# A change to a kernel

A Trainium2 kernel in raw Bass for eight cores. Each change is traced through the code before it is run; then its result is given, and at the end why.

## The inputs

From the reference program:

~~~python
kernel_name = 'mk_xattn_seq_d1_seqx_r8_f6de38'
~~~

The reference program's inputs, by name, type and shape, before any split over the cores:

~~~text
x: float32 [32, 56, 512]
ctx_4096: float32 [32, 1500, 512]
mask_BxS2_ik0: int32 [32, 1500]
L0_xattn_Wq: float32 [512, 512]
L0_xattn_bq: float32 [512]
L0_xattn_Wk: float32 [512, 512]
L0_xattn_bk: float32 [512]
L0_xattn_Wv: float32 [512, 512]
L0_xattn_bv: float32 [512]
L0_xattn_Wo: float32 [512, 512]
L0_xattn_bo: float32 [512]
L0_xattn_ln_g: float32 [512]
L0_xattn_ln_b: float32 [512]
~~~

## The kernel

This version passes the check below. Parts that the changes do not touch are left out, as marked.

~~~python
from contextlib import ExitStack
import concourse.bass as bass
from concourse import mybir
F32 = mybir.dt.float32
F32R = mybir.dt.float32r
I32 = mybir.dt.int32
ALU = mybir.AluOpType
ACT = mybir.ActivationFunctionType
AX = mybir.AxisListType
P = 128
B_ALL, L, S, D = 32, 56, 1500, 512
CORES = 8
B = B_ALL // CORES
NH, HD = 32, 16
KT = D // P
NG = 4
T = B * NG
SC = 125
NCH = S // SC
NP = 6
SP_ = S // NP
NQ = 3
SQ = S // NQ
NV = 3
NR = 3
DH = D // 2
NJ = 4
PW = 2 * L
HW = NJ * PW
NX = B * L
NT = 2
TR = NX // NT
SH = 4
NSH = NCH // SH
NPR = 6
KR = 96
EPS = 1e-5
MASKED = -3.0e38
FLOOR = -1.0e38
N_CONST = P + 4 + 3 * KT
def build_program(nc, ctxT, maskT, xT, x_rows, wqT, wkT, wvT, woT, constants, bo, ln_g, ln_b, out):
    with ExitStack() as ctx:
        def sb(name, shape, dt=F32):
            return ctx.enter_context(nc.sbuf_tensor(name + "_sb", shape, dt))
        def psum(name, shape):
            return ctx.enter_context(nc.psum_tensor(name, shape, F32))
        def sem(name):
            return ctx.enter_context(nc.semaphore(name))
        kk = sb("kk", [P, NJ, S], F32R)
        k_hi = sb("k_hi", [P, S], F32R)
        k_lo = sb("k_lo", [P, S], F32R)
        p_ring = sb("p_ring", [P, NPR, NCH, PW])
        v_sb = sb("v_sb", [P, NCH, D])
        q_nat = sb("q_nat", [P, 2, NG, B, L], F32R)
        q32 = sb("q32", [P, NG, NJ, L])
        qt = sb("qt", [P, 2, NJ, 2, L], F32R)
        p_sum = sb("p_sum", [P, 2, NJ, PW])
        m_raw = sb("m_raw", [P, 2])
        m3 = sb("m3", [P, 2, 3])
        o_rec = sb("o_rec", [P, PW])
        o_mul = sb("o_mul", [P, PW])
        o_even = sb("o_even", [P, L])
        att = sb("att", [P, NG, NX])
        ones = sb("ones", [P, 32])
        const_sb = sb("const", [P, N_CONST])
        ident = const_sb[:, 0:P]
        head_mask = const_sb[:, P:P + 2]
        even_mask, odd_mask = const_sb[:, P + 2:P + 3], const_sb[:, P + 3:P + 4]
# ... lines 69 to 82 left out
        with ExitStack() as pieces:
            raw = pieces.enter_context(nc.sbuf_tensor("raw_sb", [P, NR, KT, SP_], F32))
# ... lines 85 to 89 left out
        at = KT * NX
# ... lines 91 to 96 left out
        mask_i = v_flat[0:B, 6 * D:6 * D + S].bitcast(I32)
# ... lines 98 to 105 left out
        ps_rows = psum("ps_rows", [P, NQ, 512])
        ps_keys = [psum(f"ps_keys{i}", [P, 512]) for i in range(2)]
        ps_o = psum("ps_o", [P, 512])
# ... lines 109 to 114 left out
        consts_loaded = sem("consts_loaded")
        mask_loaded = sem("mask_loaded")
# ... lines 117 to 119 left out
        q32_loaded = sem("q32_loaded")
        wo_loaded = sem("wo_loaded")
        x_in = sem("x_in")
        ln_loaded = sem("ln_loaded")
        out_stored = sem("out_stored")
        consts_set = sem("consts_set")
        wk_hi_ready = sem("wk_hi_ready")
        wk_lo_ready = sem("wk_lo_ready")
        wv_hi_ready = sem("wv_hi_ready")
        wv_lo_ready = sem("wv_lo_ready")
        c_hi_ready = sem("c_hi_ready")
        c_lo_ready = sem("c_lo_ready")
        c_lo_ready_v = sem("c_lo_ready_v")
        qproj_done = sem("qproj_done")
        q_raw_ready = sem("q_raw_ready")
        q_hi_ready = sem("q_hi_ready")
        q_lo_ready = sem("q_lo_ready")
# ... lines 137 to 145 left out
        max_hi_ready = sem("max_hi_ready")
        max_ready = sem("max_ready")
        max_turned = sem("max_turned")
        max_row_ready = sem("max_row_ready")
        keys_done = sem("keys_done")
        exp_done = sem("exp_done")
        sum_ready = sem("sum_ready")
        pv_done = sem("pv_done")
# ... lines 154 to 164 left out
        nmean_ready = sem("nmean_ready")
        yn_ready = sem("yn_ready")
        yg_ready = sem("yg_ready")
        y_first_ready = sem("y_first_ready")
        y_last_ready = sem("y_last_ready")
        LAST = T - 1
        LO_V = (0, 3, 5)
        def low_split(b, i):
            if b == 0:
                if i in LO_V:
                    return c_lo_ready_v, LO_V.index(i) + 1
                return c_lo_ready, (1, 2, 4).index(i) + 1
            return c_lo_ready, 3 + (b - 1) * NP + i + 1
        def parts(t):
            if t == 0:
                return ("k", 0), ("v", 0), ("v", 1), ("k", 1), ("v", 2), ("k", 2)
            return ("k", 0), ("k", 1), ("k", 2), ("v", 0), ("v", 1), ("v", 2)
        def part_bank(t, kind, i):
            return (ps_k, ps_v)[parts(t).index((kind, i)) % 2]
        def bank_taken(t, kind, i):
            n = parts(t).index((kind, i))
            if n < 2 and t == 0:
                return None
            u, (was, j) = (t, parts(t)[n - 2]) if n >= 2 else (t - 1, parts(t - 1)[n + 4])
            return (k_lo_ready, u * NQ + j + 1) if was == "k" else (v_ready, u * NV + j + 1)
        block = ctx.enter_context(nc.Block())
        @block.sync
        def _(sp):
            def load_piece(b, i):
                if b or i >= NR:
                    before, j = divmod(b * NP + i - NR, NP)
                    sp.wait_ge(c_hi_ready, before * NP + j + 1)
                    sp.wait_ge(*low_split(before, j))
                sp.dma_start(raw[:, i % NR], ctxT[b, i]).then_inc(raw_loaded[i % NR], 16)
            def load_queries(b):
                if b:
                    sp.wait_ge(qt_ready, b * NG)
                for j in range(NJ):
                    for s, half in enumerate((0, 0, 1)):
                        sp.dma_start(q32[32 * s:32 * s + 32, :, j],
                                     q_nat[32 * j:32 * j + 32, half, :, b].bitcast(F32)).then_inc(q32_loaded, 16)
            def load_keys(t, j):
                sp.wait_ge(k_lo_ready, (t + 1) * NQ)
                if t:
                    sp.wait_ge(keys_done, ((t - 1) * NJ + j + 1) * NSH)
                if t % NG == 0 and t:
                    mask_row(t // NG, j)
                rows = slice(32 * j, 32 * j + 32)
                sp.dma_start(kk[0:32, j].bitcast(F32), k_hi[rows].bitcast(F32)).then_inc(kk_loaded[j], 16)
                sp.dma_start(kk[32:64, j].bitcast(F32), k_lo[rows].bitcast(F32)).then_inc(kk_loaded[j], 16)
                sp.dma_start(kk[64:96, j].bitcast(F32), k_hi[rows].bitcast(F32)).then_inc(kk_loaded[j], 16)
            def mask_row(b, j):
                sp.dma_start(kk[KR:KR + 1, j].bitcast(F32),
                             kk[100 + b:101 + b, 0].bitcast(F32)).then_inc(mask_row_loaded[j], 16)
            sp.dma_start(wk_raw[:, 0], wkT[:, 0]).then_inc(wk_loaded[0], 16)
            load_piece(0, 0)
            load_piece(0, 1)
            sp.dma_start(const_sb[:, :], constants).then_inc(consts_loaded, 16)
            sp.dma_start(wv_raw[:, 0], wvT[:, 0]).then_inc(wv_loaded[0], 16)
            load_piece(0, 2)
            load_piece(0, 3)
            sp.dma_start(x_raw, xT).then_inc(x_loaded, 16)
            sp.dma_start(wq_raw, wqT.rearrange("p (k n) -> p k n", k=KT)).then_inc(wq_loaded, 16)
            sp.dma_start(mask_i, maskT).then_inc(mask_loaded, 16)
            load_piece(0, 4)
            load_piece(0, 5)
            sp.dma_start(wk_raw[:, 1:NG], wkT[:, 1:NG]).then_inc(wk_loaded[1], 16)
            sp.dma_start(wv_raw[:, 1], wvT[:, 1]).then_inc(wv_loaded[1], 16)
            sp.wait_ge(mask_ready, 1)
            sp.wait_ge(consts_set, 1)
            sp.dma_start(kk[100:100 + B, 0].bitcast(F32), mask_bias).then_inc(mask_loaded, 16)
            for j in range(NJ):
                sp.dma_start(kk[KR:KR + 1, j].bitcast(F32), mask_bias[0:1]).then_inc(mask_row_loaded[j], 16)
            sp.wait_ge(q_lo_ready, NG)
            load_queries(0)
            sp.wait_ge(mask_loaded, 32)
            for j in range(NJ):
                load_keys(0, j)
            for i in range(NR):
                load_piece(1, i)
            for t in range(1, T):
                b, g = divmod(t, NG)
                if g == NG - 1 and b < B - 1:
                    load_queries(b + 1)
                    load_piece(b + 1, 3)
                    load_piece(b + 1, 4)
                load_keys(t, 0)
                load_keys(t, 1)
# ... lines 253 to 259 left out
                if t == (B - 1) * NG:
                    sp.wait_ge(c_hi_ready, B * NP)
                    sp.wait_ge(*low_split(B - 1, NP - 1))
                    sp.dma_start(wo_out[:, :, :], woT.rearrange("p (k n) -> p k n", k=KT)).then_inc(wo_loaded, 16)
                    sp.dma_start(bo_out[:, :], bo.partition_broadcast(P)).then_inc(wo_loaded, 16)
# ... lines 265 to 274 left out
        def _(pe):
            def project_q():
                pe.wait_ge(x_loaded, 16)
                pe.wait_ge(wq_loaded, 16)
                for g in range(NG):
                    for k in range(KT):
                        mm = nc.tensor.matmul(q_banks[g][:, 0:NX], wq_raw[:, k, g * P:(g + 1) * P],
                                              x_raw[:, k], start=(k == 0), stop=(k == KT - 1))
                    mm.then_inc(qproj_done, 1)
            def project_k(t, q, steps=range(KT)):
                b, g = divmod(t, NG)
                if steps[0] == 0:
                    if g == 0:
                        for i in (2 * q, 2 * q + 1):
                            pe.wait_ge(c_hi_ready, b * NP + i + 1)
                            pe.wait_ge(*low_split(b, i))
                    if q == 0 and t < 2:
                        pe.wait_ge(wk_lo_ready, t + 1)
                    if bank_taken(t, "k", q):
                        pe.wait_ge(*bank_taken(t, "k", q))
                bank = part_bank(t, "k", q)[:, 0:SQ]
                keys = slice(q * SQ, (q + 1) * SQ)
                for k in steps:
                    nc.tensor.matmul(bank, wk_hi[:, g, k], c_hi[:, k, keys], start=(k == 0), stop=False)
                    nc.tensor.matmul(bank, wk_hi[:, g, k], c_lo[:, k, keys], start=False, stop=False)
                    mm = nc.tensor.matmul(bank, wk_lo[:, g, k], c_hi[:, k, keys], start=False,
                                          stop=(k == KT - 1))
                if steps[-1] == KT - 1:
                    mm.then_inc(kproj_done, 1)
            def project_v(t, first, end):
                g = t % NG
                h = g // 2
                for step in range(first, end):
                    n, c, k = step // 8, step // 4 % 2, step % 4
                    if step % 8 == 0:
                        if t in (0, 2) and n == 0:
                            pe.wait_ge(wv_lo_ready, t // 2 + 1)
                        if bank_taken(t, "v", n):
                            pe.wait_ge(*bank_taken(t, "v", n))
                    at = ((g % 2) * 2 * NV + 2 * n + c) * SC
                    keys = slice(at, at + SC)
                    bank = part_bank(t, "v", n)[0:SC, c * DH:(c + 1) * DH]
                    hi, lo = c_hi[:, k, keys], c_lo[:, k, keys]
                    nc.tensor.matmul(bank, hi, wv_hi[:, h, k], start=(k == 0), stop=False)
                    nc.tensor.matmul(bank, hi, wv_lo[:, h, k], start=False, stop=False)
                    mm = nc.tensor.matmul(bank, lo, wv_hi[:, h, k], start=False, stop=(k == KT - 1))
                    if step % 8 == 7:
                        mm.then_inc(vproj_done, 1)
            def score_rows(u):
                t, j = divmod(u, NJ)
                pe.wait_ge(kk_loaded[j], 48 * (t + 1))
                pe.wait_ge(mask_row_loaded[j], 16 * (t // NG + 1))
                if j == 0:
                    pe.wait_ge(qt_ready, t + 1)
                if t == 0:
                    pe.wait_ge(q_raw_ready, NG)
                if u:
                    pe.wait_ge(max_row_ready, u)
                q = qt[0:KR + 1, t % 2, j].rearrange("p h l -> p (h l)")
                for c in range(NQ):
                    mm = nc.tensor.matmul(ps_rows[0:PW, c, 0:SQ], q, kk[0:KR + 1, j, c * SQ:(c + 1) * SQ],
                                          start=True, stop=True)
                mm.then_inc(rows_done, 1)
            def turn_max(u):
                pe.wait_ge(max_ready, u + 1)
                nc.tensor.matmul(ps_rows[KR:KR + 3, 0, 0:PW], m3[0:PW, u % 2], ident[0:PW, 0:PW],
                                 start=True, stop=True, skip_group_check=True).then_inc(max_turned, 1)
            def score_keys(u, i):
                t, j = divmod(u, NJ)
                n = u * NSH + i
                if i == 0:
                    pe.wait_ge(max_row_ready, u + 1)
                if n >= 2:
                    pe.wait_ge(exp_done, n - 1)
                q = qt[0:KR + 3, t % 2, j].rearrange("p h l -> p (h l)")
                for c in range(SH):
                    at = (i * SH + c) * SC
                    mm = nc.tensor.matmul(ps_keys[n % 2][0:SC, c * PW:(c + 1) * PW], kk[0:KR + 3, j, at:at + SC], q,
                                          start=True, stop=True)
                mm.then_inc(keys_done, 1)
            def times_v(t, heads=range(NJ)):
                g = t % NG
                pe.wait_ge(exp_done, (t * NJ + heads[-1] + 1) * NSH)
                if heads[0] == 0:
                    if t:
                        pe.wait_ge(mul_ready, t)
                    if g % 2 == 0:
                        pe.wait_ge(v_ready, (t + 2) * NV)
                    elif t == LAST:
                        pe.wait_ge(v_ready, T * NV)
                for c in range(NCH):
                    for j in heads:
                        at = g * P + 32 * j
                        nc.tensor.matmul(
                            ps_o[32 * j:32 * j + 32, 0:PW], v_sb[0:SC, c, at:at + 32],
                            p_ring[0:SC, (t * NJ + j) % NPR, c],
                            start=(c == 0), stop=(c == NCH - 1), skip_group_check=True)
            def denominators(t):
                pe.wait_ge(sum_ready, (t + 1) * NJ)
                for j in range(NJ):
                    mm = nc.tensor.matmul(
                        ps_o[32 * j:32 * j + 32, PW:2 * PW], ones[0:SC, 0:32],
                        p_sum[0:SC, t % 2, j], start=True, stop=True, skip_group_check=True)
                mm.then_inc(pv_done, 1)
            def out_product(i, g):
                if i == 0 and g == 0:
                    pe.wait_ge(wo_loaded, 32)
                    pe.wait_ge(v_ready, T * NV - 1)
                if i == 1 and g == 0:
                    pe.wait_ge(v_ready, T * NV)
                if i == 1:
                    pe.wait_ge(att_ready, T - NG + g + 1)
                mm = nc.tensor.matmul(out_banks[i][0:TR, :], att[:, g, i * TR:(i + 1) * TR],
                                      wo_out[:, g], start=(g == 0), stop=(g == NG - 1))
                if g == NG - 1:
                    mm.then_inc(out_done, 1)
            pe.wait_ge(consts_set, 1)
            pe.wait_ge(consts_loaded, 16)
            project_k(0, 0)
            project_v(0, 0, 16)
            project_k(0, 1)
            project_v(0, 16, 24)
            project_q()
            project_k(0, 2)
            project_k(1, 0)
            project_k(1, 1, range(0, 1))
            score_rows(0)
            project_k(1, 1, range(1, 4))
            project_k(1, 2, range(0, 1))
            turn_max(0)
            project_k(1, 2, range(1, 2))
            score_keys(0, 0)
            score_keys(0, 1)
            project_k(1, 2, range(2, 3))
            score_keys(0, 2)
            score_rows(1)
            project_k(1, 2, range(3, 4))
            project_v(1, 0, 5)
            turn_max(1)
            project_v(1, 5, 7)
            score_keys(1, 0)
            score_keys(1, 1)
            project_v(1, 7, 8)
            score_keys(1, 2)
            score_rows(2)
            project_v(1, 8, 14)
            turn_max(2)
            project_v(1, 14, 15)
            score_keys(2, 0)
            score_keys(2, 1)
            project_v(1, 15, 16)
            score_keys(2, 2)
            score_rows(3)
            project_v(1, 16, 22)
            turn_max(3)
            project_v(1, 22, 23)
            score_keys(3, 0)
            score_keys(3, 1)
            project_v(1, 23, 24)
            score_keys(3, 2)
            for t in range(2, LAST):
                u = (t - 1) * NJ
# ... lines 437 to 531 left out
            denominators(LAST - 1)
            turn_max(u + 2)
            out_product(1, 0)
            score_keys(u + 2, 0)
            score_keys(u + 2, 1)
            out_product(1, 1)
            score_keys(u + 2, 2)
            score_rows(u + 3)
            out_product(1, 2)
            times_v(LAST, range(0, 2))
            turn_max(u + 3)
            times_v(LAST, range(2, 3))
            score_keys(u + 3, 0)
            score_keys(u + 3, 1)
            score_keys(u + 3, 2)
            times_v(LAST, range(3, 4))
            denominators(LAST)
            out_product(1, 3)
        @block.scalar
        def _(act):
            def split_hi(b, i):
                act.wait_ge(raw_loaded[i % NR], (b * 2 + i // NR + 1) * 16)
                if b:
                    act.wait_ge(kproj_done, (b * NG - 1) * NQ + i // 2 + 1)
                    if i >= NV:
                        act.wait_ge(vproj_done, (b * NG - 1) * NV + i - NV + 1)
                nc.scalar.copy(c_hi[:, :, i * SP_:(i + 1) * SP_], raw[:, i % NR]).then_inc(c_hi_ready, 1)
            def evict_k_hi(t, q):
                g = t % NG
                act.wait_ge(kproj_done, t * NQ + q + 1)
                if t and q == 0:
                    for j in range(NJ):
                        act.wait_ge(kk_loaded[j], 48 * t)
                nc.scalar.activation(k_hi[:, q * SQ:(q + 1) * SQ], part_bank(t, "k", q)[:, 0:SQ], ACT.Identity,
                                     bias=bk_sb[:, g:g + 1]).then_inc(k_hi_ready, 1)
            def evict_v(t, n):
                g = t % NG
                act.wait_ge(vproj_done, t * NV + n + 1)
                if t >= NG and g % 2 == 0 and n == 0:
                    act.wait_ge(pv_done, t - 2)
                if t == 1 and n == 0:
                    act.wait_ge(mask_loaded, 32)
                    for j in range(NJ):
                        act.wait_ge(mask_row_loaded[j], 16)
                c = (g % 2) * 2 * NV + 2 * n
                half = slice((g // 2) * DH, (g // 2 + 1) * DH)
                nc.scalar.copy(v_sb[0:SC, c:c + 2, half], part_bank(t, "v", n)[0:SC, :].rearrange(
                    "p (c n) -> p c n", c=2)).then_inc(v_ready, 1)
            def evict_max(u):
                t, j = divmod(u, NJ)
                act.wait_ge(max_turned, u + 1)
                nc.scalar.copy(qt[KR:KR + 3, t % 2, j], ps_rows[KR:KR + 3, 0, 0:PW].rearrange(
                    "p (h l) -> p h l", h=2)).then_inc(max_row_ready, 1)
            def exps(u):
                t, j = divmod(u, NJ)
                if u >= NPR:
                    act.wait_ge(pv_done, (u - NPR) // NJ + 1)
                for i in range(NSH):
                    n = u * NSH + i
                    act.wait_ge(keys_done, n + 1)
                    nc.scalar.activation(p_ring[0:SC, u % NPR, i * SH:(i + 1) * SH],
                                         ps_keys[n % 2][0:SC, 0:SH * PW].rearrange("p (c n) -> p c n", c=SH),
                                         ACT.Exp).then_inc(exp_done, 1)
            def split_wk_hi(i):
                groups = (slice(0, 1), slice(1, NG))[i]
                act.wait_ge(wk_loaded[i], 16)
                nc.scalar.copy(wk_hi[:, groups], wk_raw[:, groups]).then_inc(wk_hi_ready, 1)
            def split_wv_hi(h):
                act.wait_ge(wv_loaded[h], 16)
                nc.scalar.copy(wv_hi[:, h], wv_raw[:, h]).then_inc(wv_hi_ready, 1)
            split_wk_hi(0)
            split_hi(0, 0)
            split_hi(0, 1)
            act.wait_ge(consts_loaded, 16)
            split_wv_hi(0)
            split_hi(0, 2)
            evict_k_hi(0, 0)
            split_hi(0, 3)
            evict_v(0, 0)
            evict_v(0, 1)
            evict_k_hi(0, 1)
            split_hi(0, 4)
            evict_v(0, 2)
            split_hi(0, 5)
            for g in range(NG):
                act.wait_ge(q_raw_ready, g + 1)
                nc.scalar.copy(q_nat[:, 0, g], q_raw[:, g].rearrange("p (b l) -> p b l", b=B)).then_inc(q_hi_ready, 1)
            split_wk_hi(1)
            evict_k_hi(0, 2)
            split_wv_hi(1)
            act.wait_ge(wk_lo_ready, 2)
            act.wait_ge(wv_lo_ready, 2)
            evict_k_hi(1, 0)
            evict_k_hi(1, 1)
            evict_max(0)
            exps(0)
            evict_k_hi(1, 2)
            evict_max(1)
            exps(1)
# ... lines 631 to 690 left out
            exps(u + 3)
            act.wait_ge(consts_set, 1)
            nc.scalar.activation(first_root[:, :], eps[:, :], ACT.Sqrt)
            def root(i):
                act.wait_ge(mv_ready, i + 1)
                nc.scalar.activation(std[0:TR, i:i + 1], mv[0:TR, i, 1:2], ACT.Sqrt,
                                     bias=eps[0:TR, :]).then_inc(std_ready, 1)
# ... lines 698 to 704 left out
        def _(dve):
            def split_lo(i):
                dve.wait_ge(c_hi_ready, i + 1)
                keys = slice(i * SP_, (i + 1) * SP_)
                nc.vector.tensor_tensor(c_lo[:, :, keys], raw[:, i % NR], c_hi[:, :, keys].bitcast(F32),
                                        ALU.subtract).then_inc(c_lo_ready_v, 1)
            def evict_k_lo(t, q):
                g = t % NG
                cols = slice(q * SQ, (q + 1) * SQ)
                dve.wait_ge(k_hi_ready, t * NQ + q + 1)
                nc.vector.scalar_tensor_tensor(
                    out=k_lo[:, cols], in0=part_bank(t, "k", q)[:, 0:SQ], scalar=bk_sb[:, g:g + 1],
                    in1=k_hi[:, cols].bitcast(F32), op0=ALU.add, op1=ALU.subtract).then_inc(k_lo_ready, 1)
            def row_max(u):
                m = m_raw[0:PW, u % 2:u % 2 + 1]
                hi = m3[0:PW, u % 2, 1:2]
                dve.wait_ge(rows_done, u + 1)
                nc.vector.tensor_reduce(m, ps_rows[0:PW, :, 0:SQ], AX.XY, ALU.max).then_inc(raw_max_ready, 1)
                dve.wait_ge(raw_max_ready, u + 1)
                nc.vector.tensor_scalar(hi.bitcast(F32R), m, FLOOR, None, ALU.max).then_inc(max_hi_ready, 1)
                dve.wait_ge(max_hi_ready, u + 1)
                nc.vector.scalar_tensor_tensor(out=m3[0:PW, u % 2, 2:3], in0=m, scalar=FLOOR, in1=hi,
                                               op0=ALU.max, op1=ALU.subtract).then_inc(max_ready, 1)
            def chunk_sum(u):
                t, j = divmod(u, NJ)
                dve.wait_ge(exp_done, (u + 1) * NSH)
                if t >= 2 and j == 0:
                    dve.wait_ge(pv_done, t - 1)
                nc.vector.tensor_reduce(p_sum[0:SC, t % 2, j], p_ring[0:SC, u % NPR].rearrange("p c n -> p n c"),
                                        AX.X, ALU.add).then_inc(sum_ready, 1)
            def normalise(t):
                b, g = divmod(t, NG)
                dve.wait_ge(pv_done, t + 1)
                nc.vector.reciprocal(o_rec[:, :], ps_o[:, PW:2 * PW]).then_inc(rec_ready, 1)
                dve.wait_ge(rec_ready, t + 1)
                nc.vector.tensor_tensor(o_mul[:, :], ps_o[:, 0:PW], o_rec[:, :], ALU.mult).then_inc(mul_ready, 1)
                dve.wait_ge(mul_ready, t + 1)
                nc.vector.tensor_scalar(o_even[:, :], o_mul[:, 0:L], even_mask, bv_sb[:, g:g + 1],
                                        ALU.mult, ALU.add).then_inc(even_ready, 1)
                dve.wait_ge(even_ready, t + 1)
                nc.vector.scalar_tensor_tensor(
                    out=att[:, g, b * L:(b + 1) * L], in0=o_mul[:, L:PW], scalar=odd_mask,
                    in1=o_even[:, :], op0=ALU.mult, op1=ALU.add).then_inc(att_ready, 1)
            def split_wk_lo(i):
                groups = (slice(0, 1), slice(1, NG))[i]
                dve.wait_ge(wk_hi_ready, i + 1)
                nc.vector.tensor_tensor(wk_lo[:, groups], wk_raw[:, groups], wk_hi[:, groups].bitcast(F32),
                                        ALU.subtract).then_inc(wk_lo_ready, 1)
            def split_wv_lo(h):
                dve.wait_ge(wv_hi_ready, h + 1)
                nc.vector.tensor_tensor(wv_lo[:, h], wv_raw[:, h], wv_hi[:, h].bitcast(F32),
                                        ALU.subtract).then_inc(wv_lo_ready, 1)
            nc.vector.memset(ones[:, :], 1.0)
            nc.vector.memset(eps[:, :], EPS)
            nc.vector.memset(m3[:, :, :], 1.0)
            nc.vector.memset(qt[KR:KR + 3, :, :, :, :].bitcast(F32), 1.0)
            nc.vector.memset(kk[KR:KR + 3, :, :].bitcast(F32), -1.0).then_inc(consts_set, 1)
            split_wk_lo(0)
            split_lo(0)
            split_wv_lo(0)
            dve.wait_ge(consts_loaded, 16)
            evict_k_lo(0, 0)
            split_lo(3)
            dve.wait_ge(mask_loaded, 16)
            nc.vector.tensor_scalar(mask_bias, mask_i, 0, MASKED, ALU.is_equal, ALU.mult).then_inc(mask_ready, 1)
            evict_k_lo(0, 1)
            for g in range(NG):
                dve.wait_ge(qproj_done, g + 1)
                nc.vector.tensor_scalar(q_raw[:, g], q_banks[g][:, 0:NX], bq_sb[:, g:g + 1], HD ** -0.5,
                                        ALU.add, ALU.mult).then_inc(q_raw_ready, 1)
            split_lo(5)
            for g in range(NG):
                dve.wait_ge(q_hi_ready, g + 1)
                nc.vector.tensor_tensor(q_nat[:, 1, g], q_raw[:, g].rearrange("p (b l) -> p b l", b=B),
                                        q_nat[:, 0, g].bitcast(F32), ALU.subtract).then_inc(q_lo_ready, 1)
            split_wk_lo(1)
            evict_k_lo(0, 2)
            split_wv_lo(1)
            evict_k_lo(1, 0)
            evict_k_lo(1, 1)
            row_max(0)
            row_max(1)
            evict_k_lo(1, 2)
            chunk_sum(0)
            row_max(2)
            chunk_sum(1)
# ... lines 791 to 818 left out
            def tile_sum(i):
                dve.wait_ge(out_done, i + 1)
                dve.wait_ge(xb_ready, 1)
                nc.vector.tensor_tensor(y[0:TR, i], out_banks[i][0:TR, :], y[0:TR, i], ALU.add).then_inc(y_ready, 1)
                dve.wait_ge(y_ready, i + 1)
                nc.vector.bn_stats(stats[0:TR, i], y[0:TR, i]).then_inc(stats_ready, 1)
                dve.wait_ge(stats_ready, i + 1)
                nc.vector.bn_aggr(mv[0:TR, i], stats[0:TR, i]).then_inc(mv_ready, 1)
            def root_inverse(i):
                dve.wait_ge(std_ready, i + 1)
                nc.vector.reciprocal(rstd[0:TR, i:i + 1], std[0:TR, i:i + 1]).then_inc(rstd_ready, 1)
            tile_sum(0)
            chunk_sum(u + 2)
            chunk_sum(u + 3)
            normalise(LAST)
            root_inverse(0)
            dve.wait_ge(rstd_ready, 1)
            nc.vector.scalar_tensor_tensor(
                out=nmean[0:TR, :], in0=mv[0:TR, 0, 0:1], scalar=-1.0, in1=rstd[0:TR, 0:1],
                op0=ALU.mult, op1=ALU.mult).then_inc(nmean_ready, 1)
            tile_sum(1)
            dve.wait_ge(ln_loaded, 32)
            dve.wait_ge(mv_ready, 2)
            nc.vector.scalar_tensor_tensor(
                out=y[0:TR, 1], in0=y[0:TR, 1], scalar=mv[0:TR, 1, 0:1], in1=g_out[0:TR, :],
                op0=ALU.subtract, op1=ALU.mult).then_inc(yg_ready, 1)
            root_inverse(1)
            dve.wait_ge(rstd_ready, 2)
            dve.wait_ge(yg_ready, 1)
            nc.vector.scalar_tensor_tensor(
                out=y[0:TR, 1], in0=y[0:TR, 1], scalar=rstd[0:TR, 1:2], in1=b_out[0:TR, :],
                op0=ALU.mult, op1=ALU.add).then_inc(y_last_ready, 1)
        @block.gpsimd
        def _(pool):
            def split_lo(b, i):
                pool.wait_ge(c_hi_ready, b * NP + i + 1)
                keys = slice(i * SP_, (i + 1) * SP_)
                nc.gpsimd.tensor_tensor(c_lo[:, :, keys], raw[:, i % NR], c_hi[:, :, keys].bitcast(F32),
                                        ALU.subtract).then_inc(c_lo_ready, 1)
            def query_blocks(t):
                b, g = divmod(t, NG)
                pool.wait_ge(q32_loaded, (b + 1) * 12 * 16)
                if t >= 2:
                    pool.wait_ge(keys_done, (t - 1) * NJ * NSH)
                nc.gpsimd.tensor_tensor(
                    qt[0:KR, t % 2], q32[0:KR, g].unsqueeze(2).to_broadcast([KR, NJ, 2, L]),
                    head_mask[0:KR].unsqueeze(1).unsqueeze(3).to_broadcast([KR, NJ, 2, L]),
                    ALU.mult).then_inc(qt_ready, 1)
            split_lo(0, 1)
            split_lo(0, 2)
            split_lo(0, 4)
            pool.wait_ge(consts_loaded, 16)
            query_blocks(0)
            for t in range(1, T):
                b, g = divmod(t, NG)
                if g == 0:
                    split_lo(b, 5)
                query_blocks(t)
                if g == NG - 1 and b < B - 1:
                    for i in range(NP - 1):
                        split_lo(b + 1, i)
            pool.wait_ge(wo_loaded, 32)
            pool.wait_ge(x_in, 16)
            nc.gpsimd.tensor_tensor(y[0:TR], y[0:TR], bo_out[0:TR, :].unsqueeze(1).to_broadcast([TR, NT, D]),
                                    ALU.add).then_inc(xb_ready, 1)
            pool.wait_ge(ln_loaded, 32)
            pool.wait_ge(yn_ready, 1)
            nc.gpsimd.tensor_tensor(y[0:TR, 0], y[0:TR, 0], g_out[0:TR, :], ALU.mult).then_inc(yn_ready, 1)
            pool.wait_ge(yn_ready, 2)
            nc.gpsimd.tensor_tensor(y[0:TR, 0], y[0:TR, 0], b_out[0:TR, :], ALU.add).then_inc(y_first_ready, 1)
def kernel(x, ctx_4096, mask_BxS2_ik0, L0_xattn_Wq, L0_xattn_bq, L0_xattn_Wk, L0_xattn_bk,
           L0_xattn_Wv, L0_xattn_bv, L0_xattn_Wo, L0_xattn_bo, L0_xattn_ln_g, L0_xattn_ln_b):
# ... lines 891 to 893 left out
    def c(a):
        return np.ascontiguousarray(a)
    def weight(w):
        return c(np.asarray(w).T.reshape(KT, P, D).transpose(1, 0, 2).reshape(P, KT * D))
    def column(v):
        return c(np.asarray(v).reshape(KT, P).T)
# ... lines 900 to 913 left out
    for core in range(CORES):
# ... lines 915 to 921 left out
    ap = {n: nc.dram_tensor(n, a.shape, mybir.dt.from_np(a.dtype), kind="ExternalInput").ap()
          for n, a in in_maps[0].items()}
    out = nc.dram_tensor("out", (NX, D), F32, kind="ExternalOutput").ap()
# ... lines 925 to 929 left out
~~~

## The check

Each version is built for the chip and then run in the instruction-level simulator with its race detector on. The run must end, and the outputs must be finite and agree with the reference within bounds. A version can fail by a data race, a semaphore race, a deadlock, NaN or inf, wrong values, a read of memory that it has not written, or a refusal by the build. The simulator fills memory that was never written with NaN and refuses most reads of bytes that still belong to an earlier tile.

## Change 1, to the kernel above

~~~diff
--- before.py
+++ after.py
@@ -56,7 +56,8 @@
         qt = sb("qt", [P, 2, NJ, 2, L], F32R)
         p_sum = sb("p_sum", [P, 2, NJ, PW])
         m_raw = sb("m_raw", [P, 2])
-        m3 = sb("m3", [P, 2, 3])
+        m3 = sb("m3", [P, 2, 3], F32R)
+        ident_r = sb("ident_r", [P, PW], F32R)
         o_rec = sb("o_rec", [P, PW])
         o_mul = sb("o_mul", [P, PW])
         o_even = sb("o_even", [P, L])
@@ -123,6 +124,8 @@
         ln_loaded = sem("ln_loaded")
         out_stored = sem("out_stored")
         consts_set = sem("consts_set")
+        rows_set = sem("rows_set")
+        ident_ready = sem("ident_ready")
         wk_hi_ready = sem("wk_hi_ready")
         wk_lo_ready = sem("wk_lo_ready")
         wv_hi_ready = sem("wv_hi_ready")
@@ -168,16 +171,16 @@
         y_first_ready = sem("y_first_ready")
         y_last_ready = sem("y_last_ready")
         LAST = T - 1
-        LO_V = (0, 3, 5)
+        LO_V = (0, 1, 3, 5)
         def low_split(b, i):
             if b == 0:
                 if i in LO_V:
                     return c_lo_ready_v, LO_V.index(i) + 1
-                return c_lo_ready, (1, 2, 4).index(i) + 1
-            return c_lo_ready, 3 + (b - 1) * NP + i + 1
+                return c_lo_ready, (2, 4).index(i) + 1
+            return c_lo_ready, 2 + (b - 1) * NP + i + 1
         def parts(t):
             if t == 0:
-                return ("k", 0), ("v", 0), ("v", 1), ("k", 1), ("v", 2), ("k", 2)
+                return ("k", 0), ("k", 1), ("v", 0), ("k", 2), ("v", 1), ("v", 2)
             return ("k", 0), ("k", 1), ("k", 2), ("v", 0), ("v", 1), ("v", 2)
         def part_bank(t, kind, i):
             return (ps_k, ps_v)[parts(t).index((kind, i)) % 2]
@@ -220,26 +223,26 @@
             load_piece(0, 0)
             load_piece(0, 1)
             sp.dma_start(const_sb[:, :], constants).then_inc(consts_loaded, 16)
+            load_piece(0, 2)
             sp.dma_start(wv_raw[:, 0], wvT[:, 0]).then_inc(wv_loaded[0], 16)
-            load_piece(0, 2)
             load_piece(0, 3)
+            load_piece(0, 4)
+            sp.dma_start(mask_i, maskT).then_inc(mask_loaded, 16)
+            load_piece(0, 5)
             sp.dma_start(x_raw, xT).then_inc(x_loaded, 16)
             sp.dma_start(wq_raw, wqT.rearrange("p (k n) -> p k n", k=KT)).then_inc(wq_loaded, 16)
-            sp.dma_start(mask_i, maskT).then_inc(mask_loaded, 16)
-            load_piece(0, 4)
-            load_piece(0, 5)
             sp.dma_start(wk_raw[:, 1:NG], wkT[:, 1:NG]).then_inc(wk_loaded[1], 16)
             sp.dma_start(wv_raw[:, 1], wvT[:, 1]).then_inc(wv_loaded[1], 16)
             sp.wait_ge(mask_ready, 1)
-            sp.wait_ge(consts_set, 1)
+            sp.wait_ge(rows_set, 1)
             sp.dma_start(kk[100:100 + B, 0].bitcast(F32), mask_bias).then_inc(mask_loaded, 16)
             for j in range(NJ):
                 sp.dma_start(kk[KR:KR + 1, j].bitcast(F32), mask_bias[0:1]).then_inc(mask_row_loaded[j], 16)
-            sp.wait_ge(q_lo_ready, NG)
-            load_queries(0)
             sp.wait_ge(mask_loaded, 32)
             for j in range(NJ):
                 load_keys(0, j)
+            sp.wait_ge(q_lo_ready, NG)
+            load_queries(0)
             for i in range(NR):
                 load_piece(1, i)
             for t in range(1, T):
@@ -328,6 +331,7 @@
                     pe.wait_ge(qt_ready, t + 1)
                 if t == 0:
                     pe.wait_ge(q_raw_ready, NG)
+                    pe.wait_ge(rows_set, 1)
                 if u:
                     pe.wait_ge(max_row_ready, u)
                 q = qt[0:KR + 1, t % 2, j].rearrange("p h l -> p (h l)")
@@ -337,8 +341,8 @@
                 mm.then_inc(rows_done, 1)
             def turn_max(u):
                 pe.wait_ge(max_ready, u + 1)
-                nc.tensor.matmul(ps_rows[KR:KR + 3, 0, 0:PW], m3[0:PW, u % 2], ident[0:PW, 0:PW],
-                                 start=True, stop=True, skip_group_check=True).then_inc(max_turned, 1)
+                nc.tensor.matmul(ps_rows[0:3, 0, 0:PW], m3[0:PW, u % 2], ident_r[0:PW],
+                                 start=True, stop=True).then_inc(max_turned, 1)
             def score_keys(u, i):
                 t, j = divmod(u, NJ)
                 n = u * NSH + i
@@ -369,9 +373,24 @@
                             ps_o[32 * j:32 * j + 32, 0:PW], v_sb[0:SC, c, at:at + 32],
                             p_ring[0:SC, (t * NJ + j) % NPR, c],
                             start=(c == 0), stop=(c == NCH - 1), skip_group_check=True)
+            def times_v_group(t, j, i):
+                pe.wait_ge(exp_done, (t * NJ + j) * NSH + i + 1)
+                at = t % NG * P + 32 * j
+                for c in range(i * SH, (i + 1) * SH):
+                    nc.tensor.matmul(
+                        ps_o[32 * j:32 * j + 32, 0:PW], v_sb[0:SC, c, at:at + 32],
+                        p_ring[0:SC, (t * NJ + j) % NPR, c],
+                        start=(c == 0), stop=(c == NCH - 1), skip_group_check=True)
             def denominators(t):
-                pe.wait_ge(sum_ready, (t + 1) * NJ)
-                for j in range(NJ):
+                if t == LAST:
+                    for i in range(NSH):
+                        pe.wait_ge(sum_ready, t * NJ + 4 + i)
+                        mm = nc.tensor.matmul(
+                            ps_o[96:P, PW:2 * PW], ones[0:SC, 0:32],
+                            p_sum[0:SC, t % 2, 3] if i == 0 else p_sum[0:SC, (t + 1) % 2, i],
+                            start=(i == 0), stop=(i == NSH - 1), skip_group_check=True)
+                pe.wait_ge(sum_ready, t * NJ + 3 if t == LAST else (t + 1) * NJ)
+                for j in range(NJ - 1 if t == LAST else NJ):
                     mm = nc.tensor.matmul(
                         ps_o[32 * j:32 * j + 32, PW:2 * PW], ones[0:SC, 0:32],
                         p_sum[0:SC, t % 2, j], start=True, stop=True, skip_group_check=True)
@@ -388,46 +407,45 @@
                                       wo_out[:, g], start=(g == 0), stop=(g == NG - 1))
                 if g == NG - 1:
                     mm.then_inc(out_done, 1)
+            project_k(0, 0)
+            project_k(0, 1)
+            project_v(0, 0, 8)
+            project_k(0, 2)
+            project_v(0, 8, 16)
+            project_q()
+            project_v(0, 16, 24)
             pe.wait_ge(consts_set, 1)
-            pe.wait_ge(consts_loaded, 16)
-            project_k(0, 0)
-            project_v(0, 0, 16)
-            project_k(0, 1)
-            project_v(0, 16, 24)
-            project_q()
-            project_k(0, 2)
+            pe.wait_ge(ident_ready, 1)
             project_k(1, 0)
-            project_k(1, 1, range(0, 1))
             score_rows(0)
-            project_k(1, 1, range(1, 4))
+            project_k(1, 1)
+            turn_max(0)
             project_k(1, 2, range(0, 1))
-            turn_max(0)
-            project_k(1, 2, range(1, 2))
             score_keys(0, 0)
             score_keys(0, 1)
-            project_k(1, 2, range(2, 3))
+            project_k(1, 2, range(1, 2))
             score_keys(0, 2)
             score_rows(1)
-            project_k(1, 2, range(3, 4))
-            project_v(1, 0, 5)
+            project_k(1, 2, range(2, 4))
+            project_v(1, 0, 4)
             turn_max(1)
-            project_v(1, 5, 7)
+            project_v(1, 4, 6)
             score_keys(1, 0)
             score_keys(1, 1)
-            project_v(1, 7, 8)
+            project_v(1, 6, 7)
             score_keys(1, 2)
             score_rows(2)
-            project_v(1, 8, 14)
+            project_v(1, 7, 13)
             turn_max(2)
-            project_v(1, 14, 15)
+            project_v(1, 13, 15)
             score_keys(2, 0)
             score_keys(2, 1)
             project_v(1, 15, 16)
             score_keys(2, 2)
             score_rows(3)
-            project_v(1, 16, 22)
+            project_v(1, 16, 21)
             turn_max(3)
-            project_v(1, 22, 23)
+            project_v(1, 21, 23)
             score_keys(3, 0)
             score_keys(3, 1)
             project_v(1, 23, 24)
@@ -537,14 +555,14 @@
             out_product(1, 1)
             score_keys(u + 2, 2)
             score_rows(u + 3)
+            times_v(LAST, range(0, 3))
+            turn_max(u + 3)
             out_product(1, 2)
-            times_v(LAST, range(0, 2))
-            turn_max(u + 3)
-            times_v(LAST, range(2, 3))
             score_keys(u + 3, 0)
             score_keys(u + 3, 1)
             score_keys(u + 3, 2)
-            times_v(LAST, range(3, 4))
+            for i in range(NSH):
+                times_v_group(LAST, 3, i)
             denominators(LAST)
             out_product(1, 3)
         @block.scalar
@@ -580,7 +598,7 @@
             def evict_max(u):
                 t, j = divmod(u, NJ)
                 act.wait_ge(max_turned, u + 1)
-                nc.scalar.copy(qt[KR:KR + 3, t % 2, j], ps_rows[KR:KR + 3, 0, 0:PW].rearrange(
+                nc.scalar.copy(qt[KR:KR + 3, t % 2, j], ps_rows[0:3, 0, 0:PW].rearrange(
                     "p (h l) -> p h l", h=2)).then_inc(max_row_ready, 1)
             def exps(u):
                 t, j = divmod(u, NJ)
@@ -602,23 +620,23 @@
             split_wk_hi(0)
             split_hi(0, 0)
             split_hi(0, 1)
+            split_hi(0, 2)
+            split_wv_hi(0)
+            split_hi(0, 3)
             act.wait_ge(consts_loaded, 16)
-            split_wv_hi(0)
-            split_hi(0, 2)
             evict_k_hi(0, 0)
-            split_hi(0, 3)
+            split_hi(0, 4)
+            split_hi(0, 5)
+            evict_k_hi(0, 1)
             evict_v(0, 0)
+            evict_k_hi(0, 2)
             evict_v(0, 1)
-            evict_k_hi(0, 1)
-            split_hi(0, 4)
-            evict_v(0, 2)
-            split_hi(0, 5)
             for g in range(NG):
                 act.wait_ge(q_raw_ready, g + 1)
                 nc.scalar.copy(q_nat[:, 0, g], q_raw[:, g].rearrange("p (b l) -> p b l", b=B)).then_inc(q_hi_ready, 1)
             split_wk_hi(1)
-            evict_k_hi(0, 2)
             split_wv_hi(1)
+            evict_v(0, 2)
             act.wait_ge(wk_lo_ready, 2)
             act.wait_ge(wv_lo_ready, 2)
             evict_k_hi(1, 0)
@@ -721,9 +739,9 @@
                 dve.wait_ge(rows_done, u + 1)
                 nc.vector.tensor_reduce(m, ps_rows[0:PW, :, 0:SQ], AX.XY, ALU.max).then_inc(raw_max_ready, 1)
                 dve.wait_ge(raw_max_ready, u + 1)
-                nc.vector.tensor_scalar(hi.bitcast(F32R), m, FLOOR, None, ALU.max).then_inc(max_hi_ready, 1)
+                nc.vector.tensor_scalar(hi, m, FLOOR, None, ALU.max).then_inc(max_hi_ready, 1)
                 dve.wait_ge(max_hi_ready, u + 1)
-                nc.vector.scalar_tensor_tensor(out=m3[0:PW, u % 2, 2:3], in0=m, scalar=FLOOR, in1=hi,
+                nc.vector.scalar_tensor_tensor(out=m3[0:PW, u % 2, 2:3], in0=m, scalar=FLOOR, in1=hi.bitcast(F32),
                                                op0=ALU.max, op1=ALU.subtract).then_inc(max_ready, 1)
             def chunk_sum(u):
                 t, j = divmod(u, NJ)
@@ -731,6 +749,14 @@
                 if t >= 2 and j == 0:
                     dve.wait_ge(pv_done, t - 1)
                 nc.vector.tensor_reduce(p_sum[0:SC, t % 2, j], p_ring[0:SC, u % NPR].rearrange("p c n -> p n c"),
+                                        AX.X, ALU.add).then_inc(sum_ready, 1)
+            def part_sum(u, i):
+                t, j = divmod(u, NJ)
+                dve.wait_ge(exp_done, u * NSH + i + 1)
+                if i == 1:
+                    dve.wait_ge(pv_done, t)
+                to = p_sum[0:SC, t % 2, j] if i == 0 else p_sum[0:SC, (t + 1) % 2, i]
+                nc.vector.tensor_reduce(to, p_ring[0:SC, u % NPR, i * SH:(i + 1) * SH].rearrange("p c n -> p n c"),
                                         AX.X, ALU.add).then_inc(sum_ready, 1)
             def normalise(t):
                 b, g = divmod(t, NG)
@@ -756,29 +782,29 @@
                                         ALU.subtract).then_inc(wv_lo_ready, 1)
             nc.vector.memset(ones[:, :], 1.0)
             nc.vector.memset(eps[:, :], EPS)
-            nc.vector.memset(m3[:, :, :], 1.0)
-            nc.vector.memset(qt[KR:KR + 3, :, :, :, :].bitcast(F32), 1.0)
-            nc.vector.memset(kk[KR:KR + 3, :, :].bitcast(F32), -1.0).then_inc(consts_set, 1)
+            nc.vector.memset(m3[:, :, :].bitcast(F32), 1.0).then_inc(consts_set, 1)
             split_wk_lo(0)
             split_lo(0)
+            split_lo(1)
             split_wv_lo(0)
+            split_lo(3)
             dve.wait_ge(consts_loaded, 16)
             evict_k_lo(0, 0)
-            split_lo(3)
+            nc.vector.tensor_copy(ident_r[:, :], ident[:, 0:PW]).then_inc(ident_ready, 1)
+            split_lo(5)
             dve.wait_ge(mask_loaded, 16)
             nc.vector.tensor_scalar(mask_bias, mask_i, 0, MASKED, ALU.is_equal, ALU.mult).then_inc(mask_ready, 1)
             evict_k_lo(0, 1)
+            evict_k_lo(0, 2)
             for g in range(NG):
                 dve.wait_ge(qproj_done, g + 1)
                 nc.vector.tensor_scalar(q_raw[:, g], q_banks[g][:, 0:NX], bq_sb[:, g:g + 1], HD ** -0.5,
                                         ALU.add, ALU.mult).then_inc(q_raw_ready, 1)
-            split_lo(5)
             for g in range(NG):
                 dve.wait_ge(q_hi_ready, g + 1)
                 nc.vector.tensor_tensor(q_nat[:, 1, g], q_raw[:, g].rearrange("p (b l) -> p b l", b=B),
                                         q_nat[:, 0, g].bitcast(F32), ALU.subtract).then_inc(q_lo_ready, 1)
             split_wk_lo(1)
-            evict_k_lo(0, 2)
             split_wv_lo(1)
             evict_k_lo(1, 0)
             evict_k_lo(1, 1)
@@ -829,7 +855,8 @@
                 nc.vector.reciprocal(rstd[0:TR, i:i + 1], std[0:TR, i:i + 1]).then_inc(rstd_ready, 1)
             tile_sum(0)
             chunk_sum(u + 2)
-            chunk_sum(u + 3)
+            for i in range(NSH):
+                part_sum(u + 3, i)
             normalise(LAST)
             root_inverse(0)
             dve.wait_ge(rstd_ready, 1)
@@ -864,7 +891,9 @@
                     qt[0:KR, t % 2], q32[0:KR, g].unsqueeze(2).to_broadcast([KR, NJ, 2, L]),
                     head_mask[0:KR].unsqueeze(1).unsqueeze(3).to_broadcast([KR, NJ, 2, L]),
                     ALU.mult).then_inc(qt_ready, 1)
-            split_lo(0, 1)
+            nc.gpsimd.memset(qt[KR:KR + 3, :, :, :, :].bitcast(F32), 1.0)
+            nc.gpsimd.memset(kk[KR:KR + 3, :, :].bitcast(F32), -1.0).then_inc(rows_set, 1)
+            pool.wait_ge(rows_set, 1)
             split_lo(0, 2)
             split_lo(0, 4)
             pool.wait_ge(consts_loaded, 16)
~~~

### Trace

1. Hunks in order.
 - `m3` becomes F32R; new `ident_r` [P, 112] F32R takes 448 bytes per partition.
 - New semaphores `rows_set` and `ident_ready`.
 - `LO_V` becomes (0, 1, 3, 5) with new `c_lo_ready` offsets; `parts(0)` is reordered, which moves the `ps_k`/`ps_v` use of t = 0.
 - SP: load order changes; the mask row waits `rows_set`; `load_queries(0)` goes behind `load_keys(0, j)`.
 - PE: `score_rows` waits `rows_set`; `turn_max` writes `ps_rows[0:3]` from F32R operands; `times_v_group` is new; `denominators(LAST)` takes parts; start, middle and tail are reordered.
 - ACT: `evict_max` reads `ps_rows[0:3]`; the start is reordered.
 - DVE: F32R views in `row_max`, new `part_sum`, `ident_r` copy, reordered start, `split_lo(1)` added.
 - Pool: memsets of `qt` and `kk` rows 96–98, and `split_lo(0, 1)` removed.

2. Space. Growth is 448 bytes. The allocations of the left-out lines 69–89 prevent a full total; the visible part and the probable split buffers come near the limit, so this remains a residual risk without a printed line to decide it.

3. Low-split counts. DVE issues `split_lo` 0, 1, 3, 5, giving `c_lo_ready_v` 1 to 4, equal to `LO_V.index(i) + 1`. Pool issues 2, 4, giving 1, 2. Batch 1 gets pieces 0–4 at t = 3 and piece 5 at t = 4: counts 3 to 8, equal to `2 + 0 + i + 1`. For b = 3 the last is 2 + 12 + 6 = 20 = 2 + 18. Raw slots: piece 4 overwrites piece 1 after `c_hi_ready` 2 and `c_lo_ready_v` 2; piece 5 after `c_hi_ready` 3 and `c_lo_ready` 1. Both readers are covered.

4. Banks of t = 0. k0 in `ps_k`, k1 in `ps_v`, v0 in `ps_k`, k2 in `ps_v`, v1 in `ps_k`, v2 in `ps_v`. `bank_taken` gives v0: `k_lo_ready` 1; k2: `k_lo_ready` 2; v1: `v_ready` 1; v2: `k_lo_ready` 3. At t = 1, k0 follows v1 (`v_ready` 2) and k1 follows v2 (`v_ready` 3). `evict_k_lo` waits `k_hi_ready`, so a `k_lo_ready` count includes the ACT reader. The PE issue order matches `parts(0)`.

5. Does the reordered start deadlock? PE k00 needs pieces 0, 1 and `wk_lo_ready` 1. k01 needs pieces 2 and 3; DVE reaches `split_lo(3)` before its `evict_k_lo(0, 0)`, and ACT's `split_hi(0, 3)` precedes its first eviction. After k00, ACT evicts and splits 4 and 5; DVE finishes k_lo00 and splits 5. v00 has `k_lo_ready` 1; k02 has `c_lo_ready_v` 4, `c_lo_ready` 2, `k_lo_ready` 2. ACT evicts k1, v0, k2, v1 in PE's order. DVE's k_lo02 precedes the q additions and needs only k_hi02. `project_q` follows v01; v02 needs `k_lo_ready` 3. ACT's q copies need `q_raw_ready`, then `split_wv_hi(1)` needs a DMA issued before SP's mask wait. No cycle.

6. SP's moved query load. `load_keys(0, j)` needs `k_lo_ready` 3 and `mask_loaded` 32; neither depends on q32. Then `q_lo_ready` 4 comes from DVE. PE's `score_rows(0)` waits `qt_ready` 1, behind Pool's `q32_loaded` 192. DVE reaches k_lo(1, 0) after that only for PE's `project_k(1, 0)`, issued before `score_rows(0)`; k(1, 1) is issued before `turn_max(0)`, so DVE's `evict_k_lo(1, 1)` ahead of `row_max(0)` is served. k(1, 2) waits `k_lo_ready` 4. Progress holds.

7. Does moving step 7 of `project_v(1)` behind `score_rows(2)` block ACT? `score_rows(2)` needs `max_row_ready` 2, from `evict_max(1)`, printed before `exps(1)`. Step 8 needs `k_lo_ready` 6, whose ACT half follows `exps(0)` and whose DVE half follows `row_max(1)`. The ACT lines after `exps(1)` are left out; step 7 still precedes `turn_max(2)`, and v2's steps stay behind `score_rows(3)`.

8. Constant rows, with every removed wait. `consts_set` now covers only ones, eps and m3. The Pool memsets write qt and kk partitions 96–98, with `rows_set` on the second. SP waits `rows_set` before the row-96 DMA. PE waits it at every t = 0 `score_rows`, hence before `score_keys` reads 97 and 98. ACT's `evict_max` write to the same qt rows follows `max_turned`, behind that PE wait. Are the two memsets both covered by one increment? Pool waits on it itself, but the Trainium skill says each Q7 core works in order on its own 16 partitions: partitions 96–98 belong to core 6 in both memsets, so the first is finished when the second is. DMA rows 100–103 are disjoint.

9. `turn_max`. Output is [3, 112] at partition 0 in bank 0; `max_ready` comes after DVE's reads of that bank, and the next `score_rows` waits `max_row_ready`. Stationary `m3[0:112, u % 2]` has 3 columns, moving `ident_r` 112. Operands are both F32R. `ident_r` has one writer, after `consts_loaded`, and PE waits `ident_ready`, which replaces its `consts_loaded` wait. Column 0 stays 1.0 from the memset, so qt row 96 stays 1, and rows 97, 98 get hi and lo. The rounded lo loses only bits far below the tolerance scale. ACT reads start partition 0 and writes start partition 96, three partitions: both quadrant starts. DVE's write of hi after the m3 memset is ordered through PE's `consts_set` wait and `rows_done`.

10. Tail, t = 15, u = 60 to 63. `chunk_sum(62)` brings `sum_ready` to 63; `part_sum(63, i)` to 64, 65, 66, matching `t * NJ + 4 + i`. Targets: `p_sum[1, 3]`, `p_sum[0, 1]`, `p_sum[0, 2]`; the last two follow `pv_done` 15, after denominators(14) read parity 0. PE reads the same addresses. Each part covers chunks 4i to 4i + 3.

11. Does the accumulation of three denominators clear a live sum? The Trainium skill states that a start clears the bits of the bank on the written quadrants. Numerators of quadrant 3 are complete after `times_v_group(LAST, 3, 2)`, and the three denominator matmuls run consecutively there. Quadrants 0–2 are finished too. Clearing bits leaves data intact, so columns 0–111 survive. The final mm is j = 2, and `pv_done` 16 follows in order.

12. Moved `times_v(LAST, range(0, 3))` before `turn_max(63)`: it waits `exp_done` 189, i.e. exps(62), whose keys precede it. Could ACT sit in `evict_max(63)` first? In the passing order `score_keys(62, 2)` needed exps(62) begun before `turn_max(63)` was issued, so exps(62) must precede that eviction in ACT's stream. `mul_ready` 15 was already demanded before `turn_max(63)`. `out_product(1, 2)` only moves later. `times_v_group` waits 190, 191, 192; slot 63 % 6 = 3, v waits inherited from `times_v`.

13. Weighing. No ordering or value fault emerges. The riskiest new access is `part_sum` writing the other parity of `p_sum`, closed by `dve.wait_ge(pv_done, t)`; next is the Pool memset, closed by `pe.wait_ge(rows_set, 1)`. The remaining doubts are SBUF room and a builder rule on the three-column F32R stationary operand. A pass is forecast.

Verdict before the run: it passes the check (chance of passing: 80 in 100).

### Result

The version passed the check. It also gave the right result on a Trainium2 chip.

## Why change 1 passed

A near version failed with a data race:

~~~text
RaceCondition: Serialization hazard (Pool instruction with Q7 core 0 writing SBUF partitions 96-111 then Pool instruction with Q7 core 6 writing SBUF partitions 96-111): the earlier instruction is Pool instruction #6 and engine Pool is only synchronized with Pool instructions through #4 when the current instruction issues; two Q7 cores both reading, or both writing, the same 16 SBUF partitions at the same time can corrupt data and hang the Pool engine (seen on trn2 hardware). Make the Pool engine wait for the earlier instruction's completion before it issues the current one.
Earlier instruction:
[cut]
~~~

From that version to this one:

~~~diff
--- before.py
+++ after.py
@@ -894,4 +894,5 @@
             nc.gpsimd.memset(qt[KR:KR + 3, :, :, :, :].bitcast(F32), 1.0)
             nc.gpsimd.memset(kk[KR:KR + 3, :, :].bitcast(F32), -1.0).then_inc(rows_set, 1)
+            pool.wait_ge(rows_set, 1)
             split_lo(0, 2)
             split_lo(0, 4)
~~~

The easiest place to break was the start of the Pool stream. The change moved two row memsets there from DVE, and both operands start at `KR` = 96. In a Pool compute instruction the Q7 cores are counted from the operand's start partition (a settled fact), so core 0 writes rows 96 to 98. The next Pool compute instruction, `split_lo(0, 2)`, writes `c_lo[:, :, keys]` from partition 0, and there core 6 serves 96 to 111. Two different cores can therefore be writing the same 16 partitions.

The rule comes from the message: the Pool engine must wait for the earlier instruction's completion. `split_lo` waits only for `c_hi_ready`, which says nothing about the memsets. The added `pool.wait_ge(rows_set, 1)` waits for the increment on the `kk` memset.

The near version lacks only that line. Its message has core 0 then core 6 writing 96-111, with instruction #6 not yet waited for. The rest of the message is cut, but the only compute instructions in the printed Pool block whose operands start at 96 are the `qt` and `kk` memsets, so #6 is one of them. The first instruction after them in which core 6 writes 96 to 111 is `split_lo(0, 2)`. The skill page adds that consecutive Pool instructions are no barrier between Q7 cores. In the starting kernel these memsets ran on DVE, so Pool had no such pair.

The trace in hindsight. Step 8 came nearest, naming the memsets and that "Pool waits on it itself", but never asked which core `split_lo(0, 2)` uses on partitions 96 to 111. Its "belong to core 6 in both memsets" is false: both operands start at 96, so it is core 0 in both; that one increment covers both still follows. Step 13 closed the Pool memset with `pe.wait_ge(rows_set, 1)`, which guards PE's reads, not the Pool pair. The recounted numbers of the other steps hold. Step 2's remark about the limit was a guess, and steps 7 and 12 leaned on left-out ACT lines; the pass settles SBUF room and the builder's acceptance of the three-column F32R operand.

To carry over. When a memset that starts at a nonzero partition moves to Pool, work out which Q7 core serves those partitions, counted from each operand's start, in it and in the Pool instructions that follow, and look for a Pool wait on its completion or an explicit drain wherever different cores write the same 16 partitions.
